# A change to a kernel

A Trainium2 kernel in raw Bass. Each change is traced through the code before it is run; then its result is given, and at the end why.

## The inputs

The reference program's inputs, by name, type and shape:

~~~text
dense_ctx: float32 [2048, 16]
ids: int32 [2048, 40]
tbl_0: float32 [125000, 64]
tbl_1: float32 [125000, 64]
tbl_2: float32 [125000, 64]
tbl_3: float32 [1000, 64]
tbl_4: float32 [1000, 64]
tbl_5: float32 [1250, 64]
tbl_6: float32 [1250, 64]
tbl_7: float32 [12500, 64]
tbl_8: float32 [1250, 64]
tbl_9: float32 [12500, 64]
tbl_10: float32 [1250, 64]
tbl_11: float32 [1250, 64]
tbl_12: float32 [1250, 64]
tbl_13: float32 [1250, 64]
tbl_14: float32 [1000, 64]
tbl_15: float32 [1000, 64]
tbl_16: float32 [12500, 64]
tbl_17: float32 [12500, 64]
tbl_18: float32 [12500, 64]
tbl_19: float32 [1000, 64]
tbl_20: float32 [1250, 64]
tbl_21: float32 [1250, 64]
tbl_22: float32 [12500, 64]
tbl_23: float32 [1250, 64]
tbl_24: float32 [1250, 64]
tbl_25: float32 [1000, 64]
tbl_26: float32 [12500, 64]
tbl_27: float32 [1250, 64]
tbl_28: float32 [1250, 64]
tbl_29: float32 [1000, 64]
tbl_30: float32 [1000, 64]
tbl_31: float32 [1000, 64]
tbl_32: float32 [1000, 64]
tbl_33: float32 [1000, 64]
tbl_34: float32 [1250, 64]
tbl_35: float32 [1250, 64]
tbl_36: float32 [1000, 64]
tbl_37: float32 [1000, 64]
tbl_38: float32 [1250, 64]
tbl_39: float32 [1000, 64]
W_top1: float32 [796, 512]
b_top1: float32 [512]
W_top2: float32 [512, 256]
b_top2: float32 [256]
W_top3: float32 [256, 1]
L0_rec_param: float32 [64, 780, 64]
~~~

## The kernel

This version passes the check below.

~~~python
from contextlib import ExitStack
import concourse.bass as bass
from concourse import mybir
F32 = mybir.dt.float32
F32R = mybir.dt.float32r
I32 = mybir.dt.int32
ALU = mybir.AluOpType
ACT = mybir.ActivationFunctionType
P = 128
E = 64
FIELDS = 40
BATCH = 2048
DENSE = 16
H1, H2 = 512, 256
TILES = FIELDS // 2
NB = 512
CHUNKS = BATCH // NB
BT = NB // P
UNITS = [(m, k) for m in range(TILES) for k in range(m + 1)]
NU = len(UNITS)
BLOCKS = [(u, jj, k == m) for u, (m, k) in enumerate(UNITS) for jj in ((0, 1) if k < m else (1,))]
NBLK = len(BLOCKS)
BLOCKS_OF = [[b for b, (v, _, _) in enumerate(BLOCKS) if v == u] for u in range(NU)]
PIECE = 10
NPIECE = NBLK // PIECE
PW = PIECE * P
RAW_SLOTS, W_SLOTS = 2, 4
G_SLOTS = 10
Q_SLOTS = 5
T_SLOTS = 3
PROD_SLOTS = 6
LAG = 2
ZB = 64
ZT = -(-NBLK // ZB)
DENSE_ROW = 16
GROUPS = 4
START = 1
HEAD_TILES = 4
HEAD_PIECES = 3
HEAD_GATHERS = 8
LAST = NU - TILES
HEAD_AT = [LAST + 6 + 3 * t for t in range(HEAD_TILES)]
SUB_DELAY = 2
def pair(i, j):
    return i * FIELDS - i * (i + 1) // 2 + j - i - 1
def z_row(b):
    t, v = divmod(b, ZB)
    return t, 32 * (v % GROUPS) + 2 * (v // GROUPS)
def first_unit(m):
    return m * (m + 1) // 2
def units_through_piece(n):
    return BLOCKS[PIECE * (n + 1) - 1][0] + 1 if n >= 0 else 0
def sums_before(u):
    return -(-(BLOCKS_OF[u][-1] + 1) // GROUPS) * GROUPS if u >= 0 else 0
def prep_step(m):
    return max(s for s in range(m) if m * m - s * s >= 9)
def prep_plan():
    transposes, splits = {}, {}
    for m in range(HEAD_TILES, TILES):
        s = prep_step(m)
        transposes.setdefault(first_unit(s), []).append(m)
        splits.setdefault(min(first_unit(s) + SUB_DELAY, first_unit(m)), []).append(m)
    return transposes, splits
def gather_plan():
    tasks = []
    for m in range(HEAD_GATHERS, TILES):
        tasks.append((prep_step(m) ** 2 - 28, "gather", m))
    for n in range(HEAD_PIECES, NPIECE):
        tasks.append((PIECE * (n - HEAD_PIECES) + 1, "split", n))
    for m in range(HEAD_GATHERS):
        tasks.append((345 + 7 * m, "gather", TILES + m))
    for n in range(HEAD_PIECES):
        tasks.append((PIECE * (NPIECE + n - HEAD_PIECES) + 1, "split", NPIECE + n))
    tasks.sort(key=lambda x: x[0])
    return [(kind, n) for _, kind, n in tasks]
def bilinear_tower(nc, tables, idx, dense_t, weights, w1z, b1c, w2p, b2c, w3c, out):
    prep_before, split_before = prep_plan()
    with ExitStack() as ctx:
        def sb(name, shape, dt=F32):
            return ctx.enter_context(nc.sbuf_tensor(name, shape, dt))
        def ps(name, shape):
            return ctx.enter_context(nc.psum_tensor(name, shape, F32))
        def sem(name):
            return ctx.enter_context(nc.semaphore(name))
        idx_all = sb("idx_all", [P, CHUNKS, FIELDS * BT], I32)
        idx_now = sb("idx_now", [P, FIELDS * BT], I32)
        rows = sb("rows", [P, G_SLOTS, BT, 2 * E])
        e_t = sb("e_t", [P, TILES, NB])
        q_even = sb("q_even", [P, Q_SLOTS, NB], F32R)
        q_odd = sb("q_odd", [P, Q_SLOTS, NB], F32R)
        w_raw = sb("w_raw", [P, RAW_SLOTS, PW])
        w_hi = sb("w_hi", [P, W_SLOTS, PW], F32R)
        w_lo = sb("w_lo", [P, W_SLOTS, PW], F32R)
        prod = sb("prod", [P, PROD_SLOTS, 2, NB])
        z_t = sb("z_t", [P, ZT, NB])
        w1 = sb("w1", [P, ZT, H1])
        w2 = sb("w2", [P, H1 // P, H2])
        w3 = sb("w3", [P, H2 // P])
        b1 = sb("b1", [P, H1 // P])
        b2 = sb("b2", [P, H2 // P])
        h1 = sb("h1", [P, H1 // P, NB])
        h2 = sb("h2", [P, H2 // P, NB])
        y = sb("y", [1, NB])
        dense = sb("dense", [DENSE, NB])
        ident = sb("ident", [P, P])
        strip = sb("strip", [P, 62])
        place = sb("place", [DENSE, 32])
        t_ps = [ps(f"t_ps{i}", [P, 2, NB]) for i in range(T_SLOTS)]
        z_ps = ps("z_ps", [P, NB])
        tr_ps = ps("tr_ps", [P, NB])
        consts = sem("consts")
        strip_written = sem("strip_written")
        idx_in = sem("idx_in")
        mlp_in = sem("mlp_in")
        idx_copied = sem("idx_copied")
        slot_reused = sem("slot_reused")
        gathered = [sem(f"gathered{i}") for i in range(G_SLOTS)]
        raw_in = [sem(f"raw_in{i}") for i in range(RAW_SLOTS)]
        dense_in = sem("dense_in")
        w_hi_ready = sem("w_hi_ready")
        w_lo_ready = sem("w_lo_ready")
        transposed = sem("transposed")
        q_hi_ready = sem("q_hi_ready")
        q_ready = sem("q_ready")
        t_ready = sem("t_ready")
        t_free = sem("t_free")
        summed = sem("summed")
        dense_placed = sem("dense_placed")
        z_copied = sem("z_copied")
        h1_ps = sem("h1_ps")
        h1_ready = sem("h1_ready")
        h2_ps = sem("h2_ps")
        h2_ready = sem("h2_ready")
        y_ps = sem("y_ps")
        y_ready = sem("y_ready")
        y_out = sem("y_out")
        block = ctx.enter_context(nc.Block())
        @block.sync
        def _(sp):
            def load_piece(c, n):
                cols = weights[:, (n % NPIECE) * PW:(n % NPIECE + 1) * PW]
                for half in range(2):
                    sp.dma_start(w_raw[E * half:E * half + E, n % RAW_SLOTS, :], cols).then_inc(
                        raw_in[n % RAW_SLOTS], 16)
            sp.dma_start(idx_all[:, :, :], idx).then_inc(idx_in, 16)
            for n in range(RAW_SLOTS):
                load_piece(0, n)
            for dst, src in ((b1[:, :], b1c), (b2[:, :], b2c), (w3[:, :], w3c), (w2[:, :, :], w2p),
                             (w1[:, :, :], w1z)):
                sp.dma_start(dst, src).then_inc(mlp_in, 16)
            with sp.Fori(0, CHUNKS) as c:
                for n in range(RAW_SLOTS, NPIECE):
                    sp.wait_ge(w_lo_ready, c * NPIECE + n - RAW_SLOTS + 1)
                    load_piece(c, n)
                with sp.If(c < CHUNKS - 1):
                    for n in range(NPIECE, NPIECE + RAW_SLOTS):
                        sp.wait_ge(w_lo_ready, c * NPIECE + n - RAW_SLOTS + 1)
                        load_piece(c, n)
        @block.gpsimd
        def _(pool):
            nc.gpsimd.memset(ident[:, :], 0.0).then_inc(consts, 1)
            nc.gpsimd.memset(place[:, :], 0.0).then_inc(consts, 1)
            pool.wait_ge(consts, 2)
            nc.gpsimd.affine_select(out=ident[:, :], in_=ident[:, :], compare_op=ALU.not_equal, fill=1.0,
                                    base=0, pattern=[[-1, P]], channel_multiplier=1).then_inc(consts, 1)
            nc.gpsimd.affine_select(out=place[:, :], in_=place[:, :], compare_op=ALU.not_equal, fill=1.0,
                                    base=DENSE_ROW, pattern=[[-1, 32]], channel_multiplier=1).then_inc(consts, 1)
            def copy_indices(c):
                nc.gpsimd.tensor_copy(idx_now[:, :], idx_all[:, c, :]).then_inc(idx_copied, 1)
                pool.wait_ge(idx_copied, c + 1)
            def gather(c, m, slot_taken):
                slot = m % G_SLOTS
                if slot_taken:
                    pool.wait_ge(transposed, c * TILES + m - G_SLOTS + 1)
                    pool.sem_inc(slot_reused, 1)
                for f in range(2):
                    for t in range(BT):
                        col = ((m % TILES) * 2 + f) * BT + t
                        nc.gpsimd.indirect_dma_start(
                            out=rows[:, slot, t, E * f:E * f + E], out_offset=None, in_=tables[(m % TILES) * 2 + f],
                            in_offset=bass.IndirectOffsetOnAxis(ap=idx_now[:, col:col + 1], axis=0),
                        ).then_inc(gathered[slot], 16)
            def split(c, n):
                pool.wait_ge(w_hi_ready, c * NPIECE + n + 1)
                nc.gpsimd.tensor_tensor(w_lo[:, n % W_SLOTS, :], w_raw[:, n % RAW_SLOTS, :],
                                        w_hi[:, n % W_SLOTS, :].bitcast(F32), ALU.subtract).then_inc(w_lo_ready, 1)
            plan = gather_plan()
            inner = [t for t in plan if t[1] < (TILES if t[0] == "gather" else NPIECE)]
            ahead = [t for t in plan if t not in inner]
            body, tail = plan[:plan.index(ahead[0])], plan[plan.index(ahead[0]):]
            assert not any(t[0] == "gather" and t in inner for t in tail)
            pool.wait_ge(idx_in, 16)
            nc.gpsimd.tensor_copy(idx_now[:, :], idx_all[:, 0, :]).then_inc(idx_copied, 1)
            pool.wait_ge(idx_copied, 1)
            for kind, n in [("gather", 0), ("split", 0), ("gather", 1), ("gather", 2), ("gather", 3),
                            ("split", 1), ("gather", 4), ("split", 2)] + [
                                ("gather", m) for m in range(5, HEAD_GATHERS)]:
                if kind == "gather":
                    gather(0, n, False)
                else:
                    split(0, n)
            with pool.Fori(0, CHUNKS) as c:
                for kind, n in body:
                    if kind == "gather":
                        gather(c, n, n >= G_SLOTS)
                    else:
                        split(c, n)
                with pool.If(c < CHUNKS - 1):
                    for slot in range(G_SLOTS):
                        pool.wait_ge(gathered[slot], (c + 1) * (TILES // G_SLOTS) * 2 * BT * 16)
                    copy_indices(nc.s_assert_within(c + 1, 1, CHUNKS - 1))
                for kind, n in tail:
                    if n < NPIECE and kind == "split":
                        split(c, n)
                        continue
                    with pool.If(c < CHUNKS - 1):
                        if kind == "gather":
                            gather(c, n, True)
                        else:
                            split(c, n)
        @block.scalar
        def _(act):
            def round_weights(c, n, slot_taken):
                act.wait_ge(raw_in[n % RAW_SLOTS], (c * (NPIECE // RAW_SLOTS) + n // RAW_SLOTS + 1) * 32)
                if slot_taken:
                    act.wait_ge(t_ready, START + c * NU + units_through_piece(n - W_SLOTS))
                nc.scalar.activation(w_hi[:, n % W_SLOTS, :], w_raw[:, n % RAW_SLOTS, :],
                                     ACT.Copy).then_inc(w_hi_ready, 1)
            def prepare(c, m, slot_taken):
                act.wait_ge(transposed, c * TILES + m + 1)
                if m >= TILES:
                    act.wait_ge(t_free, c * NU + (LAST + m - TILES) + 1 + T_SLOTS)
                tile, slot = m % TILES, m % Q_SLOTS
                nc.scalar.activation(e_t[:, tile, :], tr_ps[:, :], ACT.Copy)
                if slot_taken:
                    act.wait_ge(t_ready, START + c * NU + first_unit(m - Q_SLOTS + 1))
                nc.scalar.activation(q_even[0:E, slot, :], tr_ps[0:E, :], ACT.Copy)
                nc.scalar.activation(q_odd[E:P, slot, :], tr_ps[E:P, :], ACT.Copy).then_inc(q_hi_ready, 1)
            def copy_z(c, t):
                if t < ZT - 1:
                    act.wait_ge(summed, START + c * NBLK + (t + 1) * ZB)
                else:
                    act.wait_ge(dense_placed, START + c + 1)
                nc.scalar.activation(z_t[:, t, :], z_ps[:, :], ACT.Copy).then_inc(z_copied, 1)
            def tower(c):
                for h in range(H1 // P):
                    act.wait_ge(h1_ps, c * (H1 // P) + h + 1)
                    nc.scalar.activation(h1[:, h, :], t_ps[h // 2][:, h % 2, :], ACT.Relu,
                                         bias=b1[:, h:h + 1]).then_inc(h1_ready, 1)
                for h in range(H2 // P):
                    act.wait_ge(h2_ps, c * (H2 // P) + h + 1)
                    nc.scalar.activation(h2[:, h, :], t_ps[2][:, h, :], ACT.Relu,
                                         bias=b2[:, h:h + 1]).then_inc(h2_ready, 1)
                act.wait_ge(y_ps, c + 1)
                nc.scalar.activation(y[:, :], t_ps[2][0:1, 0, :], ACT.Copy).then_inc(y_ready, 1)
                act.wait_ge(y_ready, START + c + 1)
                act.dma_start(out[:, bass.ds(c * NB, NB)], y[:, :]).then_inc(y_out, 16)
                act.wait_ge(y_out, (c + 1) * 16)
            act.sem_inc(z_copied, START)
            act.sem_inc(y_ready, START)
            for n in range(HEAD_PIECES):
                round_weights(0, n, False)
            for m in range(HEAD_TILES):
                prepare(0, m, False)
            act.wait_ge(mlp_in, 5 * 16)
            with act.Fori(0, CHUNKS) as c:
                act.wait_ge(dense_placed, START + c)
                act.dma_start(dense[:, :], dense_t[:, bass.ds(c * NB, NB)]).then_inc(dense_in, 16)
                for u, (m, k) in enumerate(UNITS):
                    for tile in prep_before.get(u, ()):
                        prepare(c, tile, tile >= Q_SLOTS)
                    if u in HEAD_AT:
                        with act.If(c < CHUNKS - 1):
                            prepare(c, TILES + HEAD_AT.index(u), True)
                    for b in BLOCKS_OF[u]:
                        if b % PIECE == 0:
                            n = b // PIECE + HEAD_PIECES
                            if n < NPIECE:
                                round_weights(c, n, True)
                            else:
                                with act.If(c < CHUNKS - 1):
                                    round_weights(c, n, True)
                    for b in BLOCKS_OF[max(u - LAG - 1, 0)]:
                        if u > LAG and b % ZB == ZB - 1:
                            copy_z(c, b // ZB)
                copy_z(c, ZT - 1)
                tower(c)
        @block.vector
        def _(dve):
            dve.sem_inc(t_free, T_SLOTS)
            nc.vector.memset(strip[:, :], 0.0).then_inc(strip_written, 1)
            dve.wait_ge(strip_written, 1)
            nc.vector.memset(strip[0:E, 30:31], 1.0).then_inc(strip_written, 1)
            nc.vector.memset(strip[E:P, 31:32], 1.0).then_inc(strip_written, 1)
            def remainders(c, m):
                tile, slot = m % TILES, m % Q_SLOTS
                dve.wait_ge(q_hi_ready, c * TILES + m + 1)
                nc.vector.tensor_tensor(q_even[E:P, slot, :], e_t[0:E, tile, :],
                                        q_even[0:E, slot, :].bitcast(F32), ALU.subtract)
                nc.vector.tensor_tensor(q_odd[0:E, slot, :], e_t[E:P, tile, :],
                                        q_odd[E:P, slot, :].bitcast(F32), ALU.subtract).then_inc(q_ready, 1)
            for m in range(HEAD_TILES):
                remainders(0, m)
            with dve.Fori(0, CHUNKS) as c:
                for u, (m, k) in enumerate(UNITS):
                    for tile in split_before.get(u, ()):
                        remainders(c, tile)
                    if u - SUB_DELAY in HEAD_AT:
                        with dve.If(c < CHUNKS - 1):
                            remainders(c, TILES + HEAD_AT.index(u - SUB_DELAY))
                    dve.wait_ge(t_ready, START + c * NU + u + 1)
                    dve.wait_ge(summed, START + c * NBLK + sums_before(u - PROD_SLOTS))
                    dst, src = prod[:, u % PROD_SLOTS, :, :], t_ps[u % T_SLOTS]
                    if k < m:
                        nc.vector.tensor_tensor(dst, src[:, :, :],
                                                e_t[:, k, :].unsqueeze(1).broadcast_to([P, 2, NB]),
                                                ALU.mult).then_inc(t_free, 1)
                    else:
                        nc.vector.tensor_tensor(dst[0:E, 1, :], src[0:E, 1, :], e_t[0:E, k, :],
                                                ALU.mult).then_inc(t_free, 1)
        @block.tensor
        def _(pe):
            for s in (t_ready, summed, dense_placed):
                pe.sem_inc(s, START)
            pe.wait_ge(consts, 4)
            pe.wait_ge(strip_written, 3)
            def transpose_tile(c, m, ps_taken):
                slot = m % G_SLOTS
                pe.wait_ge(gathered[slot], (c * (TILES // G_SLOTS) + m // G_SLOTS + 1) * 2 * BT * 16)
                if ps_taken:
                    pe.wait_ge(q_hi_ready, c * TILES + m)
                for t in range(BT):
                    last = nc.tensor.transpose(tr_ps[:, P * t:P * t + P], rows[:, slot, t, :], ident[:, :])
                last.then_inc(transposed, 1)
            def bilinear(c, u):
                m, k = UNITS[u]
                if k == 0:
                    pe.wait_ge(q_ready, c * TILES + m + 1)
                pe.wait_ge(t_free, c * NU + u + 1)
                if u == 2:
                    pe.wait_ge(y_ready, START + c)
                for b in BLOCKS_OF[u]:
                    _, jj, _ = BLOCKS[b]
                    n, o = b // PIECE, b % PIECE * P
                    if b % PIECE == 0:
                        pe.wait_ge(w_lo_ready, c * NPIECE + n + 1)
                    q = (q_even, q_odd)[jj][:, m % Q_SLOTS, :]
                    dst = t_ps[u % T_SLOTS][:, jj, :]
                    nc.tensor.matmul(dst, w_hi[:, n % W_SLOTS, o:o + P], q, start=True, stop=False)
                    last = nc.tensor.matmul(dst, w_lo[:, n % W_SLOTS, o:o + P], q, start=False, stop=True)
                last.then_inc(t_ready, 1)
            def sum_group(c, first):
                group = sorted(range(first, first + GROUPS), key=lambda b: BLOCKS[b][2])
                if first % ZB == 0:
                    pe.wait_ge(z_copied, START + c * ZT + first // ZB)
                pe.wait_ge(t_free, c * NU + BLOCKS[first + GROUPS - 1][0] + 1 + T_SLOTS)
                for b in group:
                    last = sum_halves(b)
                last.then_inc(summed, GROUPS)
            def sum_halves(b):
                u, jj, half = BLOCKS[b]
                t, v = divmod(b, ZB)
                g, r = v % GROUPS, v // GROUPS
                last_block = min(NBLK, (t + 1) * ZB) - 1
                K = E if half else P
                dense_follows = t == ZT - 1 and g == 0
                return nc.tensor.matmul(z_ps[32 * g:32 * g + 32, :], strip[0:K, 30 - 2 * r:62 - 2 * r],
                                        prod[0:K, u % PROD_SLOTS, jj, :], start=r == 0,
                                        stop=b > last_block - GROUPS and not dense_follows)
            def tower(c):
                nc.tensor.matmul(z_ps[0:32, :], place[:, :], dense[:, :], start=False, stop=True).then_inc(
                    dense_placed, 1)
                for t in range(ZT):
                    pe.wait_ge(z_copied, START + c * ZT + t + 1)
                    for h in range(H1 // P):
                        last = nc.tensor.matmul(t_ps[h // 2][:, h % 2, :], w1[:, t, P * h:P * h + P], z_t[:, t, :],
                                                start=t == 0, stop=t == ZT - 1)
                        if t == ZT - 1:
                            last.then_inc(h1_ps, 1)
                for k in range(H1 // P):
                    pe.wait_ge(h1_ready, c * (H1 // P) + k + 1)
                    for h in range(H2 // P):
                        last = nc.tensor.matmul(t_ps[2][:, h, :], w2[:, k, P * h:P * h + P], h1[:, k, :],
                                                start=k == 0, stop=k == H1 // P - 1)
                        if k == H1 // P - 1:
                            last.then_inc(h2_ps, 1)
                for k in range(H2 // P):
                    pe.wait_ge(h2_ready, c * (H2 // P) + k + 1)
                    last = nc.tensor.matmul(t_ps[2][0:1, 0, :], w3[:, k:k + 1], h2[:, k, :],
                                            start=k == 0, stop=k == H2 // P - 1)
                last.then_inc(y_ps, 1)
            for m in range(HEAD_TILES):
                transpose_tile(0, m, m > 0)
            pe.wait_ge(mlp_in, 5 * 16)
            with pe.Fori(0, CHUNKS) as c:
                done = 0
                for u in range(NU):
                    for tile in prep_before.get(u, ()):
                        transpose_tile(c, tile, True)
                    if u in HEAD_AT:
                        with pe.If(c < CHUNKS - 1):
                            transpose_tile(c, TILES + HEAD_AT.index(u), True)
                    bilinear(c, u)
                    while done < NBLK and BLOCKS[done + GROUPS - 1][0] <= u - LAG:
                        sum_group(c, done)
                        done += GROUPS
                pe.wait_ge(dense_in, (c + 1) * 16)
                for b in range(done, NBLK, GROUPS):
                    sum_group(c, b)
                tower(c)
def kernel(**inputs):
    import numpy as np
    import concourse.bacc as bacc
    from concourse.bass_utils import run_bass_kernel_spmd
    tables = [np.ascontiguousarray(inputs[f"tbl_{f}"]) for f in range(FIELDS)]
    ids = np.asarray(inputs["ids"]).reshape(CHUNKS, BT, P, FIELDS)
    idx = np.ascontiguousarray(ids.transpose(2, 0, 3, 1).reshape(P, CHUNKS, FIELDS * BT))
    order = []
    for u, jj, half in BLOCKS:
        m, k = UNITS[u]
        j = 2 * m + jj
        order += [pair(2 * k, j), pair(2 * k, j) if half else pair(2 * k + 1, j)]
    weights = np.ascontiguousarray(np.asarray(inputs["L0_rec_param"])[:, order, :].reshape(E, NBLK * P))
    w_top1 = np.asarray(inputs["W_top1"])
    w1z = np.zeros((ZT, P, H1), w_top1.dtype)
    for b, (u, jj, half) in enumerate(BLOCKS):
        t, r = z_row(b)
        w1z[t, r] = w_top1[order[2 * b]]
        if not half:
            w1z[t, r + 1] = w_top1[order[2 * b + 1]]
    w1z[ZT - 1, DENSE_ROW:DENSE_ROW + DENSE] = w_top1[FIELDS * (FIELDS - 1) // 2:]
    arrays = {
        "idx": idx,
        "dense_t": np.ascontiguousarray(np.asarray(inputs["dense_ctx"]).T),
        "weights": weights,
        "w1z": np.ascontiguousarray(w1z.transpose(1, 0, 2)),
        "b1c": np.ascontiguousarray(np.asarray(inputs["b_top1"]).reshape(H1 // P, P).T),
        "w2p": np.ascontiguousarray(np.asarray(inputs["W_top2"]).reshape(H1 // P, P, H2).transpose(1, 0, 2)),
        "b2c": np.ascontiguousarray(np.asarray(inputs["b_top2"]).reshape(H2 // P, P).T),
        "w3c": np.ascontiguousarray(np.asarray(inputs["W_top3"]).reshape(H2 // P, P).T),
    }
    nc = bacc.Bacc("TRN2", target_bir_lowering=False, num_devices=1)
    def dram(name, a):
        return nc.dram_tensor(name, a.shape, mybir.dt.from_np(a.dtype), kind="ExternalInput").ap()
    table_aps = [dram(f"tbl_{f}", a) for f, a in enumerate(tables)]
    aps = {name: dram(name, a) for name, a in arrays.items()}
    out = nc.dram_tensor("y_out_dram", (1, BATCH), F32, kind="ExternalOutput").ap()
    bilinear_tower(nc, table_aps, aps["idx"], aps["dense_t"], aps["weights"], aps["w1z"], aps["b1c"], aps["w2p"],
                   aps["b2c"], aps["w3c"], out)
    arrays.update({f"tbl_{f}": a for f, a in enumerate(tables)})
    r = run_bass_kernel_spmd(nc, [arrays], core_ids=[0])
    return r.results[0]["y_out_dram"].reshape(BATCH, 1)
~~~

## The check

Each version is built for the chip and then run in the instruction-level simulator with its race detector on. The run must end, and the outputs must be finite and agree with the reference within bounds. A version can fail by a data race, a semaphore race, a deadlock, NaN or inf, wrong values, a read of memory that it has not written, or a refusal by the build. The simulator fills memory that was never written with NaN and refuses most reads of bytes that still belong to an earlier tile.

## Change 1, to the kernel above

~~~diff
--- before.py
+++ after.py
@@ -37,7 +37,8 @@
 START = 1
 HEAD_TILES = 4
 HEAD_PIECES = 3
-HEAD_GATHERS = 8
+HEAD_GATHERS = 10
+POOL_FROM = 9
 LAST = NU - TILES
 HEAD_AT = [LAST + 6 + 3 * t for t in range(HEAD_TILES)]
 SUB_DELAY = 2
@@ -61,18 +62,24 @@
         transposes.setdefault(first_unit(s), []).append(m)
         splits.setdefault(min(first_unit(s) + SUB_DELAY, first_unit(m)), []).append(m)
     return transposes, splits
-def gather_plan():
-    tasks = []
-    for m in range(HEAD_GATHERS, TILES):
-        tasks.append((prep_step(m) ** 2 - 28, "gather", m))
-    for n in range(HEAD_PIECES, NPIECE):
-        tasks.append((PIECE * (n - HEAD_PIECES) + 1, "split", n))
-    for m in range(HEAD_GATHERS):
-        tasks.append((345 + 7 * m, "gather", TILES + m))
-    for n in range(HEAD_PIECES):
-        tasks.append((PIECE * (NPIECE + n - HEAD_PIECES) + 1, "split", NPIECE + n))
-    tasks.sort(key=lambda x: x[0])
-    return [(kind, n) for _, kind, n in tasks]
+def pool_plan():
+    gather_time, split_time = 13, 4.5
+    gathers = list(range(HEAD_GATHERS, TILES + HEAD_GATHERS))
+    splits = list(range(POOL_FROM, NPIECE))
+    now, plan = 0.0, []
+    while gathers or splits:
+        rounded = PIECE * (splits[0] - HEAD_PIECES) + 3 if splits else float("inf")
+        freed = float("inf")
+        if gathers:
+            before = gathers[0] - G_SLOTS
+            freed = prep_step(before) ** 2 if before >= HEAD_TILES else 0
+        if rounded <= max(now, freed):
+            plan.append(("split", splits.pop(0)))
+            now = max(now, rounded) + split_time
+        else:
+            plan.append(("gather", gathers.pop(0)))
+            now = max(now, freed) + gather_time
+    return plan
 def bilinear_tower(nc, tables, idx, dense_t, weights, w1z, b1c, w2p, b2c, w3c, out):
     prep_before, split_before = prep_plan()
     with ExitStack() as ctx:
@@ -181,43 +188,32 @@
                             in_offset=bass.IndirectOffsetOnAxis(ap=idx_now[:, col:col + 1], axis=0),
                         ).then_inc(gathered[slot], 16)
             def split(c, n):
+                if n == POOL_FROM:
+                    pool.wait_ge(w_lo_ready, c * NPIECE + n)
                 pool.wait_ge(w_hi_ready, c * NPIECE + n + 1)
                 nc.gpsimd.tensor_tensor(w_lo[:, n % W_SLOTS, :], w_raw[:, n % RAW_SLOTS, :],
                                         w_hi[:, n % W_SLOTS, :].bitcast(F32), ALU.subtract).then_inc(w_lo_ready, 1)
-            plan = gather_plan()
-            inner = [t for t in plan if t[1] < (TILES if t[0] == "gather" else NPIECE)]
-            ahead = [t for t in plan if t not in inner]
-            body, tail = plan[:plan.index(ahead[0])], plan[plan.index(ahead[0]):]
-            assert not any(t[0] == "gather" and t in inner for t in tail)
+            plan = pool_plan()
+            turn = plan.index(("gather", TILES))
             pool.wait_ge(idx_in, 16)
             nc.gpsimd.tensor_copy(idx_now[:, :], idx_all[:, 0, :]).then_inc(idx_copied, 1)
             pool.wait_ge(idx_copied, 1)
-            for kind, n in [("gather", 0), ("split", 0), ("gather", 1), ("gather", 2), ("gather", 3),
-                            ("split", 1), ("gather", 4), ("split", 2)] + [
-                                ("gather", m) for m in range(5, HEAD_GATHERS)]:
-                if kind == "gather":
-                    gather(0, n, False)
-                else:
-                    split(0, n)
+            for m in range(HEAD_GATHERS):
+                gather(0, m, False)
             with pool.Fori(0, CHUNKS) as c:
-                for kind, n in body:
-                    if kind == "gather":
+                for at, (kind, n) in enumerate(plan):
+                    if at == turn:
+                        with pool.If(c < CHUNKS - 1):
+                            for slot in range(G_SLOTS):
+                                pool.wait_ge(gathered[slot], (c + 1) * (TILES // G_SLOTS) * 2 * BT * 16)
+                            copy_indices(nc.s_assert_within(c + 1, 1, CHUNKS - 1))
+                    if kind == "split":
+                        split(c, n)
+                    elif n < TILES:
                         gather(c, n, n >= G_SLOTS)
                     else:
-                        split(c, n)
-                with pool.If(c < CHUNKS - 1):
-                    for slot in range(G_SLOTS):
-                        pool.wait_ge(gathered[slot], (c + 1) * (TILES // G_SLOTS) * 2 * BT * 16)
-                    copy_indices(nc.s_assert_within(c + 1, 1, CHUNKS - 1))
-                for kind, n in tail:
-                    if n < NPIECE and kind == "split":
-                        split(c, n)
-                        continue
-                    with pool.If(c < CHUNKS - 1):
-                        if kind == "gather":
+                        with pool.If(c < CHUNKS - 1):
                             gather(c, n, True)
-                        else:
-                            split(c, n)
         @block.scalar
         def _(act):
             def round_weights(c, n, slot_taken):
@@ -299,6 +295,12 @@
                                         q_even[0:E, slot, :].bitcast(F32), ALU.subtract)
                 nc.vector.tensor_tensor(q_odd[0:E, slot, :], e_t[E:P, tile, :],
                                         q_odd[E:P, slot, :].bitcast(F32), ALU.subtract).then_inc(q_ready, 1)
+            def split(c, n):
+                dve.wait_ge(w_hi_ready, c * NPIECE + n + 1)
+                nc.vector.tensor_tensor(w_lo[:, n % W_SLOTS, :], w_raw[:, n % RAW_SLOTS, :],
+                                        w_hi[:, n % W_SLOTS, :].bitcast(F32), ALU.subtract).then_inc(w_lo_ready, 1)
+            for n in range(HEAD_PIECES):
+                split(0, n)
             for m in range(HEAD_TILES):
                 remainders(0, m)
             with dve.Fori(0, CHUNKS) as c:
@@ -308,6 +310,10 @@
                     if u - SUB_DELAY in HEAD_AT:
                         with dve.If(c < CHUNKS - 1):
                             remainders(c, TILES + HEAD_AT.index(u - SUB_DELAY))
+                    for b in BLOCKS_OF[u]:
+                        n = b // PIECE + HEAD_PIECES
+                        if b % PIECE == PIECE - 2 and n < POOL_FROM:
+                            split(c, n)
                     dve.wait_ge(t_ready, START + c * NU + u + 1)
                     dve.wait_ge(summed, START + c * NBLK + sums_before(u - PROD_SLOTS))
                     dst, src = prod[:, u % PROD_SLOTS, :, :], t_ps[u % T_SLOTS]
@@ -318,6 +324,10 @@
                     else:
                         nc.vector.tensor_tensor(dst[0:E, 1, :], src[0:E, 1, :], e_t[0:E, k, :],
                                                 ALU.mult).then_inc(t_free, 1)
+                with dve.If(c < CHUNKS - 1):
+                    dve.wait_ge(w_lo_ready, (c + 1) * NPIECE)
+                    for n in range(NPIECE, NPIECE + HEAD_PIECES):
+                        split(c, n)
         @block.tensor
         def _(pe):
             for s in (t_ready, summed, dense_placed):
~~~

### Trace

1. The hunks, in order.
   - Constants: `HEAD_GATHERS` goes 8→10, and `POOL_FROM = 9` is new.
   - `pool_plan` replaces `gather_plan`. It orders gathers 10..29 and splits 9..39.
   - Pool `split` gains a wait on `w_lo_ready` at piece 9.
   - The Pool head loses splits 0..2 and gains gathers 8, 9. The index copy moves to `turn`.
   - DVE gains `split`, used for head pieces 0..2, then pieces 3..8 inside the unit loop, then pieces 40..42 at the chunk end after a wait for `(c + 1) * NPIECE`. These touch `w_lo`, `w_raw`, `w_hi`, `w_hi_ready` and `w_lo_ready`.

2. Counts. There are 20 tiles, so NU = 210, NBLK = 380 + 20 = 400 and NPIECE = 40. Each chunk must add 40 to `w_lo_ready`. For c=0, DVE gives 3 + 6 (b = 8, 18, ..., 58 give n = 3..8), Pool gives 31 (9..39), total 40. At the chunk end DVE adds 3 for the next chunk, whose loop adds 6, then Pool 31, reaching 80. In the last chunk the `If` skips the extra 3. The counts agree.

3. Can two engines' increments of `w_lo_ready` meet one wait out of order? Pool's first increment in a chunk follows `pool.wait_ge(w_lo_ready, c * NPIECE + n)` with n = 9, so all nine DVE increments have landed. DVE's piece 40 follows `dve.wait_ge(w_lo_ready, (c + 1) * NPIECE)`, so Pool's piece 39 has landed. Each value is produced by one known increment. SP's waits (1 for piece 4, 37..40 for pieces 40..43) and PE's `c * NPIECE + n + 1` therefore each name one split.

4. Buffer reuse with DVE as writer. DVE split n writes `w_lo[n % 4]`. The old reader is the PE matmuls of piece n-4. DVE waits for `w_hi_ready` n+1, and ACT raised it after `t_ready >= START + c*NU + units_through_piece(n - W_SLOTS)`. For n=4 that is START+7, covering block 9 in unit 6. For n=40 it covers piece 36. For n=3 in chunk 1 it is START+210, all of chunk 0. In the head the slots are fresh. The overwrite is ordered through ACT.
   `w_hi` slot reuse by ACT at n+4 must follow the DVE read at n. The `t_ready` it awaits comes from PE after `w_lo_ready` n+1, which the DVE instruction raises at completion.
   `w_raw` is reloaded by SP only after `w_lo_ready` n+1, and DVE's first read is ordered after the load by ACT's `raw_in` wait of both halves.

5. Is the new DVE operand form legal? All three operands are SBUF, [128, 1280], starting at partition 0, so the two inputs share a quadrant. The Trainium skill's VectorE page names different starting quadrants as the hang condition, which is absent here. The form (F32 minus bitcast F32R into F32R) matches `remainders`. No PSUM operand is added.

6. Can DVE's in-loop split block the pipeline? First trip: b=8 is unit 5, n=3. ACT rounds piece 3 at b=0 with a wait of only START. Next: n=4 at b=18, unit 11. ACT rounds it at unit 6 once unit 6 is done, and PE unit 6 needs `t_free` 7, i.e. DVE unit 3. DVE has finished units through 10. Last: n=8 at b=58, unit 32. ACT rounds it at b=50 in unit 28, needing t_ready through block 49, also unit 28. That unit needs piece 5, split by DVE at b=28, and t_free from unit 25. ACT's earlier `prepare(7)` and the like need transposes PE issues at earlier units. Raw piece 8 needs w_lo_ready 5. Nothing circles back to unit 32.
   `sum_group` after unit u needs DVE through unit u-2 only, so PE does not demand the blocked unit first.

7. The Pool order. Clock by hand: gathers 10..14 end at 65, where the split-9 threshold is 63. Split 9 ends at 69.5, gather 15 at 82.5, splits 10, 11 at 91.5, gather 16 at 104.5, splits 12..14 at 118, gather 17 at 131, splits 15, 16 at 140, gather 18 at 153, splits 17, 18 at 162, gather 19 at 175, splits 19..21 at 188.5, then gather 20.
   Can a gather wait for a transpose that needs a split behind it? Gather m precedes split n only if `10(n-3)+3 > s²`, s being the prep step of m-10. PE reaches block s² using pieces below n-2, already split. ACT may have to round piece n on the way. Its raw load needs w_lo_ready n-3, also already given. No cycle that way.

8. Can a split wait for ACT work that needs a gather behind it? Tile m is transposed at block (m-1)² for m≥5. Tile 16 needs block 225, yet gather 16 precedes split 12 (rounded at block 90). Tile 10 needs 81 and is the first Pool item. Tile 19 needs 324 and is gathered before split 19, rounded at 160. Next-chunk tiles 20..23 are transposed at units 196..205, from block 373, after all in-chunk roundings (piece 39 at b=360). Those pieces need none of these gathers.

9. Head gathers 8, 9 use untouched slots 8, 9. Gather 10 reuses slot 0 after `transposed` 1. At chunk 1 it waits for 21, tile 20 of the carried numbering, transposed at the end of chunk 0. Gather 29 waits for 20, tile 19, and refills slot 9.

10. Index turnover. `turn` is gather 20, after gathers 10..19. Each slot then has 2 gathers × 8 DMAs × 16 = 256 per chunk, and the wait is `(c+1)*2*2*4*16` = 256(c+1). Chunk 1 gives 512: slot 0 has gathers 0, 10, 20, 30. All index reads are complete before `copy_indices`, whose own wait is c+2. Only this chunk's increments can fill that count, since gather 20 is behind it.

11. Chunk end. DVE waits for 40, then splits 40..42 with w_hi_ready 41..43. ACT rounds them at b=370, 380, 390, before `copy_z` and `tower`. Those waits need t_ready through piece 38, and DVE has already consumed every unit. Raw piece 42 needs w_lo_ready 39. PE's tower does not need DVE. Pool's last splits wait for w_hi only, and a late gather 29 needs tile 19's transpose at block 324, already passed.

12. Forecast. No fault was reached. The riskiest new access is DVE's write of pieces 40..42 while Pool owned the same semaphore and slots. It is closed by `dve.wait_ge(w_lo_ready, (c + 1) * NPIECE)` together with ACT's `t_ready` wait. The arithmetic per piece is unchanged, so values should agree. A small residual risk lies in the hand-run Pool schedule.

Verdict before the run: it passes the check (chance of passing: 88 in 100).

### Result

The version deadlocked.

~~~text
DeadlockException: Deadlock detected!
simulate(): machine quiescent with 5 timeline(s) still parked — deadlock:
  Core 0: ACT waits for SP, SP waits for PL, PL waits for PE, PE waits for ACT.
  The program has branches, so an instruction said to be still to come may never run.
  Core 0: ACT is stuck at I-1820 (RegisterAlu, just before kernel.py:223): raw_in0 (Sem116) is 672 and must be >= 704. SP I-72 (DMACopy, kernel.py:150) adds 16 on each pass of its loop, and SP is stuck in that loop at I-72; 39 more instructions would add to it.
  Core 0: SP is stuck at I-72 (DMACopy, kernel.py:150): w_lo_ready (Sem120) is 40 and must be >= 41. PL I-684 (TensorTensor, kernel.py:194) adds 1 on each pass of its loop, and PL is stuck in that loop at I-651; 39 more instructions would add to it.
  Core 0: PL is stuck at I-651 (EventSemaphore, just before kernel.py:186): transposed (Sem121) is 24 and must be >= 25. PE I-3423 (Matmult, kernel.py:343) adds 1 on each pass of its loop, and PE is stuck in that loop at I-5660; 19 more instructions would add to it.
  Core 0: PE is stuck at I-5660 (RegisterAlu, just before kernel.py:377): z_copied (Sem128) is 6 and must be >= 7. ACT I-1453 (Activation, kernel.py:240) adds 1 on each pass of its loop, and ACT is stuck in that loop at I-1820; 6 more instructions would add to it.
  Core 0: DVE is stuck at I-3282 (EventSemaphore, just before kernel.py:321): t_ready (Sem124) is 207 and must be >= 208. PE I-3387 (Matmult, kernel.py:360) adds 1 on each pass of its loop, and PE is stuck in that loop at I-5660; 209 more instructions would add to it.
~~~

## Trying a fix

ACT wants `raw_in0` 704 = 22 * 32, the load of piece 42, rounded at block 390 in unit 204. SP loads piece 42 only after `w_lo_ready` 42 - `RAW_SLOTS` + 1 = 41, the split of piece 40; step 11 says 39. The change moved that split from Pool to DVE's chunk end. DVE is at unit 206, wanting `t_ready` 208. PE finished unit 205 and wants `z_copied` 7 before `sum_group` 384. ACT raises that in `copy_z(c, 5)`, which follows the round of piece 42 in unit 204. The true ring is ACT, SP, DVE, PE, ACT; PL merely runs ahead into chunk 1. Split 40 must therefore come before unit 204's demands. Placing 40 to 42 by the rule of pieces 3 to 8 keeps DVE as their engine.

~~~diff
--- before.py
+++ after.py
@@ -315,4 +315,9 @@
                         if b % PIECE == PIECE - 2 and n < POOL_FROM:
                             split(c, n)
+                        if b % PIECE == PIECE - 2 and n >= NPIECE:
+                            with dve.If(c < CHUNKS - 1):
+                                if n == NPIECE:
+                                    dve.wait_ge(w_lo_ready, (c + 1) * NPIECE)
+                                split(c, n)
                     dve.wait_ge(t_ready, START + c * NU + u + 1)
                     dve.wait_ge(summed, START + c * NBLK + sums_before(u - PROD_SLOTS))
@@ -325,8 +330,4 @@
                         nc.vector.tensor_tensor(dst[0:E, 1, :], src[0:E, 1, :], e_t[0:E, k, :],
                                                 ALU.mult).then_inc(t_free, 1)
-                with dve.If(c < CHUNKS - 1):
-                    dve.wait_ge(w_lo_ready, (c + 1) * NPIECE)
-                    for n in range(NPIECE, NPIECE + HEAD_PIECES):
-                        split(c, n)
         @block.tensor
         def _(pe):
~~~

Blocks 378, 388 and 398 put splits 40, 41 and 42 in DVE units 198, 203 and 208; ACT rounds them in units 194, 199 and 204, needing DVE only through unit 201. Split 40 frees the load of piece 42. The new risk is DVE waiting at unit 198 for Pool's split 39, but ACT rounds 39 in unit 189 and Pool's gathers need only tile 19's transpose at unit 171. Counts stay 40 per chunk. A later-chunk fault may remain hidden. Chance of passing: 88 in 100.

The patched version passed the check.

The run confirms that pieces 40 to 42, split in DVE's unit loop, end the deadlock with no race or wrong value; the patched version was not run on a chip. The patch cures the fault. Moving 41 and 42 is more than this cycle asked for, and no run tested those moves alone. DVE now waits for Pool's split 39 at unit 198 instead of after its last unit.

## Why change 1 failed

The deciding rule is the code's own wait arithmetic: a reload waits for the split that frees its ring slot, `n - RAW_SLOTS + 1`, so that split must not depend on anything behind the reload. Before the change Pool made split 40, placed at key 371 of its plan and independent of DVE's last unit. A chip would hang too: the Trainium skill's debugging page lists unsatisfiable semaphore waits as a cause of hangs.

The trace in hindsight. Step 11 failed: "Raw piece 42 needs w_lo_ready 39." The code has `RAW_SLOTS, W_SLOTS = 2, 4`, and the trace used 4 for `RAW_SLOTS`. The true count is 41, which only DVE's own tail split of piece 40 gives. Its "DVE has already consumed every unit" assumed the end of the loop, though ACT rounds piece 42 inside unit 204, ahead of `copy_z` there. PE's `z_copied` wait was never set against that order.

The same slip stands in step 3 (piece 4 waits for 3, and pieces 40..43 for 39..42), step 6 (raw piece 8 needs 7) and step 7 (n-1, not n-3). The no-cycle findings of steps 6 and 7 for in-chunk pieces are not contradicted by the runs: the patched version keeps those splits where the change put them, and it passed.

To carry over. When a producer of a shared ring moves to another engine or to the end of a loop, compute each reload wait with that ring's own slot count, and check whether any engine needs the reload before the new producer's point is reached.
